# A change to a kernel

A Trainium2 kernel in raw Bass. Each change is traced through the code before it is run; then its result is given, and at the end why.

## The inputs

From the reference program:

~~~python
kernel_name = 'mk_conv_attn_hybrid_d2_conv_nhwc384_r4_b7fde9'
~~~

The reference program's inputs, by name, type and shape:

~~~text
x: float32 [16, 16, 16, 96]
L0_conv_qkv_w: float32 [288, 96]
L0_conv_qkv_b: float32 [288]
L0_conv_proj_w: float32 [96, 96]
L0_conv_proj_b: float32 [96]
L0_conv_logit_scale: float32 [12, 1, 1]
L0_conv_cpb_w1: float32 [128, 2]
L0_conv_cpb_b1: float32 [128]
L0_conv_cpb_w2: float32 [12, 128]
L1_attn_qkv_w: float32 [96, 288]
L1_attn_qkv_b: float32 [288]
L1_attn_proj_w: float32 [96, 96]
L1_attn_proj_b: float32 [96]
L1_attn_gate: float32 [96]
L1_ffn_gate_w: float32 [96, 4]
L1_ffn_gate_b: float32 [4]
L1_ffn_w1: float32 [4, 96, 384]
L1_ffn_b1: float32 [4, 384]
L1_ffn_w2: float32 [4, 384, 96]
L1_ffn_b2: float32 [4, 96]
~~~

## The kernel

This version passes the check below. Parts that the changes do not touch are left out, as marked.

~~~python
from contextlib import ExitStack
import numpy as np
import concourse.bass as bass
from concourse import mybir
F32 = mybir.dt.float32
F16 = mybir.dt.float16
BF16 = mybir.dt.bfloat16
F32R = mybir.dt.float32r
ALU = mybir.AluOpType
ACT = mybir.ActivationFunctionType
AX = mybir.AxisListType
B, HW, C = 16, 16, 96
T = HW * HW
# ... lines 14 to 17 left out
WIN, SHIFT = 8, 4
KEYS = 64
# ... lines 20 to 22 left out
NEAR = QBLOCK + BAND
# ... lines 24 to 34 left out
EXPERTS, TOP, HID = 4, 2, 384
# ... lines 36 to 40 left out
def build(nc, a, out):
    ctx = ExitStack()
    with ctx:
        def sb(name, shape, dt=F32):
            return ctx.enter_context(nc.sbuf_tensor(name, shape, dt))
        def sem(name):
            return ctx.enter_context(nc.semaphore(name))
# ... lines 48 to 69 left out
        band_f = sb("band_f", [P, 2, NEAR])
# ... lines 71 to 90 left out
        score_banks = [ctx.enter_context(nc.psum_tensor(f"score_banks{i}", [P, 2, 512], F32)) for i in range(2)]
        w1_loaded, w2_loaded, experts_loaded = sem("w1_loaded"), sem("w2_loaded"), sem("experts_loaded")
        tables_set, bias_split = sem("tables_set"), sem("bias_split")
        buffers = [attention_buffers(sb, layer) for layer in range(2)]
        s = locals()
        setup = loads_and_tables(nc, sb, sem, a, s)
        layers = [attention(nc, sb, sem, s, layer) for layer in range(2)]
        whole_program(nc, s, setup, layers, experts(nc, sb, sem, s, out))
# ... lines 99 to 120 left out
def set_once_pool(pool, nc, bufs, layer, done):
# ... lines 122 to 131 left out
    for v in vals:
        for g in range(2):
            rows = slice(g * KEYS, (g + 1) * KEYS)
            nc.gpsimd.memset(v[rows, :, :, g * vd + d:g * vd + d + 1], 1.0).then_inc(done, 1)
# ... lines 136 to 145 left out
def first_guess(act, nc, value, log, guess, ready, logged, guessed, part=0):
    act.wait_ge(*ready)
    nc.scalar.activation(log, value, ACT.Ln).then_inc(logged, 1)
    act.wait_ge(logged, part + 1)
    nc.scalar.activation(guess, log, ACT.Exp, scale=-0.5).then_inc(guessed, 1)
# ... lines 151 to 158 left out
def loads_and_tables(nc, sb, sem, a, s):
# ... lines 160 to 164 left out
    NREL = (2 * WIN - 1) ** 2
# ... lines 166 to 176 left out
    cpb_t = sb("cpb_t", [KEYS, NREL])
    cpb_x = sb("cpb_x", [KEYS, WIN, 2 * WIN - 1, WIN])
    bias_f = sb("bias_f", [KEYS, PAIRS0, KEYS])
    bias_k = sb("bias_k", [KEYS, PAIRS0, KEYS])
    slot_tail = sb("slot_tail", [P, 2, 2, SLOT0 - 3 * D0])
    logit = sb("logit", [P, HEADS0])
    col_dram = nc.dram_tensor("col_scratch", (HEADS0, WIN, (2 * WIN - 1) * WIN), F32)
    x_loaded = [sem(f"x_loaded{i}") for i in range(4)]
    perm_loaded = sem("perm_loaded")
    table_loaded, mask_loaded = sem("table_loaded"), sem("mask_loaded")
    weights_loaded = sem("weights_loaded")
    xT_ready, xT_copied, stats_ready = sem("xT_ready"), sem("xT_copied"), sem("gn_stats_ready")
    gn_step, gn_group, gn_sums = sem("gn_step"), sem("gn_group"), sem("gn_sums")
    cpb_mm, cpb_relu, cpb_exp, cpb_table, table_step = (sem("cpb_mm"), sem("cpb_relu"), sem("cpb_exp"),
                                                        sem("cpb_table"), sem("table_step"))
    col_stored, bias_loaded = sem("col_stored"), sem("bias_loaded")
    key_loaded, factor_set = sem("key_loaded"), sem("factor_set")
    half_set = sem("half_set")
    set_once, group_loaded, w_qkv1_loaded, w_proj1_loaded = (sem("set_once"), sem("group_loaded"),
                                                             sem("w_qkv1_loaded"), sem("w_proj1_loaded"))
    bias_rounded, tails_set = sem("bias_rounded"), sem("tails_set")
    gn_logged, gn_guessed, gn_newton_step = sem("gn_logged"), sem("gn_guessed"), sem("gn_newton_step")
# ... lines 199 to 206 left out
    wsq_ready, wsums_ready, wscale_step, wscale_pow = (sem("wsq_ready"), sem("wsums_ready"), sem("wscale_step"),
                                                       sem("wscale_pow"))
    scale_step, inv_step = sem("scale_step"), sem("inv_step")
    side = 2 * WIN - 1
    def group_sums(part):
        first, end = GROUP_PARTS[part]
        return bank[2 + part][0:C, 0:2 * (end - first)].rearrange("c (a b) -> c a b", a=2)
    def store_columns(eng):
        eng.wait_ge(cpb_table, 1)
        for half in range(2):
# ... lines 217 to 226 stand in the diff
        sp.dma_start(perm[:], a["permutations"]).then_inc(perm_loaded, 16)
        xv = token_pairs(a["x"])
        for i in range(4):
            part = slice(i * B // 4, (i + 1) * B // 4)
            sp.dma_start(x_pairs[:, part, :], xv[:, part, :]).then_inc(x_loaded[i], 16)
        sp.dma_start(s["w_qkv"][0][:], a["w_qkv0"]).then_inc(weights_loaded, 16)
        sp.dma_start(s["w_proj"][0][:], a["w_proj0"]).then_inc(weights_loaded, 16)
# ... lines 234 to 240 stand in the diff
        sp.dma_start(s["w2"][:], a["w2"]).then_inc(s["w2_loaded"], 16)
        sp.dma_start(s["earlier"][:], a["earlier"].partition_broadcast(P)).then_inc(s["experts_loaded"], 16)
    def gpsimd_program(pool):
        nc.gpsimd.memset(minus_half[:], -0.5).then_inc(half_set, 1)
        pool.dma_start(logit[:], a["logit_scale"].partition_broadcast(P)).then_inc(mask_loaded, 16)
        pool.dma_start(slot_tail[:], a["slot_tail"]).then_inc(mask_loaded, 16)
        pool.dma_start(s["band_f"][:], a["band_mask"]).then_inc(mask_loaded, 16)
        pool.wait_ge(half_set, 1)
        for layer in range(2):
            set_once_pool(pool, nc, s["buffers"][layer], layer, set_once)
        pool.wait_ge(set_once, SET_ONCE)
# ... lines 252 to 257 stand in the diff
    def scalar_program(act):
        act.dma_start(cpb_w1[:], a["cpb_w1"]).then_inc(table_loaded, 16)
        act.dma_start(rel_table[:], a["rel_table"]).then_inc(table_loaded, 16)
        act.dma_start(cpb_w2[:], a["cpb_w2"]).then_inc(table_loaded, 16)
        act.dma_start(group_avg[:], a["group_avg"]).then_inc(group_loaded, 16)
        act.preload_act_table_set("natural_log_exp_and_others")
        act.wait_ge(cpb_mm, 1)
        nc.scalar.activation(cpb_h[:], bank[3][:, 0:2 * NREL], ACT.Relu).then_inc(cpb_relu, 1)
        act.wait_ge(cpb_mm, 2)
        nc.scalar.activation(cpb_e[:], bank[2][0:KEYS, 0:NREL], ACT.Exp, scale=-1.0).then_inc(cpb_exp, 1)
    def scalar_logit(act):
        act.wait_ge(scale_step, 1)
        nc.scalar.activation(logit[:], logit[:], ACT.Exp).then_inc(scale_step, 1)
    def scalar_images(act, images):
        for b in images:
            act.wait_ge(xT_ready, b + 1)
            nc.scalar.activation(xT_all[:, b, :], score_banks[1][0:C, b % 2, 0:T], ACT.Copy).then_inc(xT_copied, 1)
    def scalar_group(act, part):
        u = slice(*GROUP_PARTS[part])
        first_guess(act, nc, gn_var[:, u], gn_log[:, u], gn_guess[:, u], (gn_step, 5 * part + 5), gn_logged, gn_guessed,
                    part)
    def scalar_bias(act):
        act.wait_ge(bias_loaded, 16 * WIN)
        nc.scalar.activation(s["bias_h"][0:KEYS, :], bias_f[:].rearrange("p h j -> p (h j)"),
                             ACT.Copy).then_inc(bias_rounded, 1)
    def scalar_key_factor(act):
        act.wait_ge(key_loaded, 16 * WIN)
        keys = bias_k[:].rearrange("k (t r) q -> k r t q", r=2)
        for r in range(2):
            nc.scalar.activation(s["key_factor"][r * KEYS:(r + 1) * KEYS, :, :], keys[:, r], ACT.Exp).then_inc(
                factor_set, 1)
    def tensor_program(pe):
        pe.wait_ge(table_loaded, 16 * 3)
        nc.tensor.matmul(bank[3][:, 0:2 * NREL], cpb_w1[:], rel_table[:], start=True, stop=True).then_inc(cpb_mm, 1)
        pe.wait_ge(perm_loaded, 16)
    def tensor_table(pe):
        pe.wait_ge(cpb_relu, 1)
        for half in range(2):
            rows = slice(half * KEYS // 2, (half + 1) * KEYS // 2)
            last = nc.tensor.matmul(bank[2][rows, 0:NREL], cpb_w2[:, rows], cpb_h[:, half * NREL:(half + 1) * NREL],
# ... lines 298 to 313 left out
        nc.tensor.matmul(group_sums(part), group_avg[:], gn_sum[:, :, slice(*GROUP_PARTS[part])], start=True,
                         stop=True).then_inc(gn_group, 1)
    def tensor_weight_sums(pe):
        pe.wait_ge(wsq_ready, 1)
        nc.tensor.matmul(score_banks[0][:, 0, 0:2 * C], ones97[:], wsq[:], start=True,
                         stop=True).then_inc(wsums_ready, 1)
    def vector_program(v):
# ... lines 321 to 337 stand in the diff
            nc.vector.bn_stats(stats[:, b, :], xT_all[:, b, :]).then_inc(stats_ready, 1)
    def vector_identities(v):
        v.wait_ge(perm_loaded, 16)
        v.tensor_copy(s["ident_bf"][:], ident)
        v.tensor_copy(s["ident_h"][:], ident)
        for part in range(2):
            rows = slice(part * KEYS, (part + 1) * KEYS)
            v.tensor_scalar(s["twice_ident"][rows, :].rearrange("p (w q) -> p w q", w=2),
                            perm[rows, 0, None, rows].to_broadcast([KEYS, 2, KEYS]), QK_SCALE0 * QK_SCALE0, None,
                            ALU.mult)
    def vector_tails(v):
        for k in range(2):
            tail = s["buffers"][0]["stacks"][k][:, :, 3 * D0:].rearrange("p (a h) e -> p a h e", a=2)
            v.tensor_copy(tail, slot_tail[:, k, :, None, :].to_broadcast([P, 2, HEADS0, SLOT0 - 3 * D0])).then_inc(
                tails_set, 1)
    def vector_weight_squares(v):
        v.wait_ge(w_qkv1_loaded, 16)
        v.tensor_tensor(wsq[:], w_qkv1[0:K1, 0:2 * C], w_qkv1[0:K1, 0:2 * C], ALU.mult).then_inc(wsq_ready, 1)
    def vector_head_scale(v):
        v.wait_ge(scale_step, 2)
        v.memset(head_scale[:, HEADS0:], QK_SCALE0)
        v.tensor_scalar(head_scale[:, 0:HEADS0], logit[:], QK_SCALE0, None, ALU.mult).then_inc(inv_step, 1)
# ... lines 360 to 386 left out
        u = slice(*GROUP_PARTS[part])
        newton_root(v, gn_scale[:, u], gn_var[:, u], gn_guess[:, u], gn_tmp[:, u], gn_guessed, gn_newton_step, part)
        v.scalar_tensor_tensor(gn_shift[:, u], gn_mean[:, u], -1.0, gn_scale[:, u], ALU.mult,
                               ALU.mult).then_inc(s["tables_set"], 1)
        v.wait_ge(s["tables_set"], part + 1)
    def vector_weight_max(v):
        v.wait_ge(wsums_ready, 1)
        v.tensor_reduce(wmax[:], score_banks[0][:, 0, 0:2 * C].rearrange("p (a c) -> p a c", a=2), AX.X,
                        ALU.max).then_inc(wscale_step, 1)
    def vector_second_attention(v):
        v.tensor_copy(s["band"][:], s["band_f"][:])
        v.wait_ge(w_proj1_loaded, 16)
        v.tensor_scalar(s["w_proj"][1][0:C, :], s["w_proj"][1][0:C, :], s["gate_vec"], None, ALU.mult)
        v.wait_ge(wscale_step, 1)
        v.tensor_scalar(wmax[:], wmax[:], float(K1), 1e-30, ALU.mult, ALU.max).then_inc(wscale_step, 1)
    def vector_bias_split(v):
        v.wait_ge(bias_rounded, 1)
        v.tensor_tensor(s["bias_h"][KEYS:P, :], bias_f[:].rearrange("p h j -> p (h j)"), s["bias_h"][0:KEYS, :],
                        ALU.subtract).then_inc(s["bias_split"], 1)
    def key_factor_ready(v):
        v.wait_ge(factor_set, 2)
    def vector_scales(v):
# ... lines 409 to 415 left out
        v.tensor_scalar(exp_scale1[:], exp_scale1[:], float(D1) ** -0.5, None, ALU.mult)
    def tables_ready(eng):
        eng.wait_ge(s["tables_set"], 1)
        eng.wait_ge(set_once, SET_ONCE + 2)
        eng.wait_ge(tails_set, 2)
    def weights_ready(pe):
        pe.wait_ge(weights_loaded, 16 * 2)
    return {"weight_scale": gpsimd_weight_scale, "act_key_factor": scalar_key_factor, "weight_max": vector_weight_max,
            "images_copied": tensor_images_copied, "act_images": scalar_images, "act_group": scalar_group, "act_logit": scalar_logit,
            "pe_images": tensor_images, "pe_table": tensor_table, "pe_group": tensor_group, "pe_weight_sums": tensor_weight_sums,
            "dve_images": vector_images, "dve_group_sums": vector_group_sums, "identities": vector_identities,
# ... lines 427 to 433 stand in the diff
def norm_statistics(v, s, q, part, image_done):
    u, step, P3 = slice(*NORM_PARTS[part]), q["ln_step"], 3 * part
    half, total, dif, var = s["ln_half"][:, u, :], s["ln_sum"][:, u], s["ln_dif"][:, u], s["ln_var"][:, u]
    v.wait_ge(image_done, NORM_PARTS[part][1] // PER_IMAGE)
    v.tensor_tensor(total, half[:, :, 1], half[:, :, 4], ALU.add)
    v.tensor_tensor(dif, half[:, :, 1], half[:, :, 4], ALU.subtract)
    v.tensor_tensor(var, half[:, :, 2], half[:, :, 5], ALU.add).then_inc(step, 1)
# ... lines 441 to 459 left out
def at_least(eng, semaphore, count):
    if not (isinstance(count, int) and count <= 0):
        eng.wait_ge(semaphore, count)
def attention(nc, sb, sem, s, layer):
# ... lines 464 to 471 left out
    half = heads // 2 * keys
# ... lines 473 to 488 left out
    probs = bufs["probs"]
    probsT = sb("probsT" + L, [P, pairs, P])
    rsum = sb("rsum" + L, [P, heads])
    o_tm = sb("o_tm" + L, [P, PER_IMAGE, C])
    xn_tm = sb("xn_tm" + L, [P, PER_IMAGE, C])
    qk_bank, v_bank, t_bank, o_bank = bank
    stackT_ps = t_bank[:].bitcast(F16)
    OT_AT = 128
    INPUT_AT = TILES3 * KEYS
    pair_of = [2 * (i % TILES3) + i // TILES3 for i in range(pairs)] if first else list(range(pairs))
    names = ("xn_ready", "xnT_ps", "xnT_ready", "qk_proj_ready", "v_proj_ready", "squares_ready", "squares_summed",
             "sumsq_ready", "log_ready", "guess_ready", "newton_step", "rnorm_ready", "qk_ready", "q_hi", "k_hi",
             "stack_ready", "stackT_ready", "qkT_ready", "v_ready", "row_group_done", "scores_ready",
             "negmax_ready", "shifted_ready", "probs_ready", "probsT_ready", "probsT_copied_a", "probsT_copied_b",
             "pv_ready", "rsum_ready", "o_ready", "oT_ready", "oT_copied", "proj_out_ready", "x_ready",
             "stat_ready", "ln_step", "ln_logged", "ln_guessed", "ln_newton_step")
    if first:
        names += ("w1_split", "w2_split", "w1_rounded", "w2_rounded")
    q = {n: sem(n + L) for n in names}
    def on(n):
        return not isinstance(n, int) or 0 <= n < UNITS
    def pe_stacks(pe, n, k):
        if on(n + 1):
            at_least(pe, q["stack_ready"], n + 2)
            st = stacks[(k + 1) % len(stacks)][:].rearrange("p h e -> p (h e)")
            for t in range(2 * TILES3):
                last = pe.transpose(stackT_ps[:, t * P:(t + 1) * P], st[:, t * P:(t + 1) * P], ident_h[:])
            last.then_inc(q["stackT_ready"], 1)
    def pe_bias(pe, n, k):
        if on(n):
            at_least(pe, q["probsT_copied_a"], n - 1)
            at_least(pe, q["probsT_copied_b"], n - 1)
            pe.matmul(score_banks[k][:, 0, 0:half], s["twice_ident"][:], s["bias_h"][:], start=True, stop=False,
                      skip_group_check=True)
    def pe_mask(pe, k):
        for g2 in range(2):
            Sg = score_banks[k][:, g2, 0:half]
# ... lines 526 to 528 left out
    def pe_products(pe, k, together):
        S = score_banks[k]
        for t in range(TILES3):
            for g in together:
                g2 = g // 2 if first else g
                rows = slice(slot * g, slot * (g + 1))
                at = (t * 2 + g % 2) * KEYS if first else t * keys
                for w in range(P // qrows):
                    k0 = w * KEYS if first else k * P + w * QBLOCK + FAR
                    last = pe.matmul(S[w * qrows:(w + 1) * qrows, g2, at:at + keys],
                                     qT[rows, t, w * qrows:(w + 1) * qrows], kT[rows, t, k0:k0 + keys],
                                     start=first and g == 2 and t == 0, stop=True, skip_group_check=True)
        return last
    def pe_first_row_groups(pe, n, k):
        if on(n):
            at_least(pe, q["qkT_ready"], n + 1)
            pe_products(pe, k, (0, 2)).then_inc(q["row_group_done"], 1)
    def pe_second_row_groups(pe, n, k):
        if on(n):
            at_least(pe, q["row_group_done"], n + 1)
            pe_products(pe, k, (1, 3)).then_inc(q["scores_ready"], 1)
    def pe_scores(pe, n, b, k):
        if on(n):
            if k == 0 and on(n + 2):
                at_least(pe, q["xnT_ready"], b + 2)
            at_least(pe, q["qkT_ready"], n + 1)
            pe_mask(pe, k)
            pe_products(pe, k, (0, 1)).then_inc(q["scores_ready"], 1)
    def buffer_of(k, odd, ahead):
        return vals[(2 * odd + k + ahead) % len(vals)]
    def pe_values(pe, n, b, k, odd):
        if on(n - 1):
            at_least(pe, q["probsT_copied_a"], n)
            if first:
                at_least(pe, q["probsT_copied_b"], n)
            at_least(pe, q["v_ready"], n)
# ... lines 565 to 569 left out
            for h2 in range(pairs):
                for w in range(P // qrows):
                    rows = slice(w * qrows, (w + 1) * qrows)
                    last = pe.matmul(o_bank[rows, pair_of[h2] * 2 * vd:(pair_of[h2] + 1) * 2 * vd],
                                     probsT[:, h2, rows], buffer_of(k, odd, -1)[:, w, pair_of[h2], :],
                                     start=True, stop=True)
            last.then_inc(q["pv_ready"], 1)
    def pe_project_qk(pe, n, b, k, x):
        if on(n + 2):
            at = halo + k * P
            if k == 0 and (first or not on(n)):
                at_least(pe, q["xnT_ready"], b + 2)
            at_least(pe, q["qk_ready"], n + 2)
            pe.matmul(qk_bank[:, 0:2 * C], x[:, at:at + P], w_qkv[:, 0:2 * C], start=True,
                      stop=True).then_inc(q["qk_proj_ready"], 1)
    def pe_shift(pe, n, k):
        if on(n):
            at_least(pe, q["negmax_ready"], n + 1)
            for g2 in range(2):
                Sg = score_banks[k][:, g2, 0:half].rearrange("p (h j) -> p h j", j=keys)
# ... lines 590 to 592 left out
            last.then_inc(q["shifted_ready"], 1)
    def pe_project_v(pe, u, k, x):
        if on(u):
            at_least(pe, q["v_ready"], u)
# ... lines 597 to 601 left out
            last.then_inc(q["v_proj_ready"], 1)
    def pe_output_transpose(pe, u, b):
        if on(u - 1):
            at_least(pe, q["o_ready"], u)
            to = o_bank[0:C, OT_AT:OT_AT + T]
            if first:
                quarters = to.rearrange("c (i a t) -> c i a t", i=PER_IMAGE, a=4)
                pe.transpose(quarters[:, :, 1:3, :], o_tm[:, 0, :], perm[:, 2, :])
                last = pe.transpose(quarters[:, :, 0:4:3, :], o_tm[:, 1, :], perm[:, 3, :])
            else:
                pairs_of = to.rearrange("c (i k j) -> c k j i", i=PER_IMAGE, k=PER_IMAGE)
# ... lines 613 to 623 left out
    def pe_probs_transpose(pe, u, k):
        if on(u):
            at_least(pe, q["probs_ready"], u + 1)
            for i in range(pairs):
                to = score_banks[k][:, i // TILES3, (i % TILES3) * P:(i % TILES3 + 1) * P]
                last = pe.transpose(to, probs[:, i * P:(i + 1) * P], ident)
            last.then_inc(q["probsT_ready"], 1)
    def pe_step(pe, b, k, odd, between=None):
# ... lines 632 to 655 left out
        if k == 1 and on(n + 3):
            at_least(pe, q["xn_ready"], b + 3)
            for i in range(PER_IMAGE):
                last = pe.transpose(score_banks[0][0:C, i, INPUT_AT:INPUT_AT + P], xn_tm[:, i, :], ident)
            last.then_inc(q["xnT_ps"], 1)
# ... lines 661 to 668 left out
    def act_values(act, n, k, odd):
        if on(n + 1):
            at_least(act, q["v_proj_ready"], n + 2)
            at_least(act, q["pv_ready"], n + 2 - len(vals))
            to = buffer_of(k, odd, 1)
# ... lines 674 to 676 left out
            for rows, windows in ((low, near), (high, far)):
                nc.scalar.activation(to[low, windows, :, 0:d], src[rows, :, :, 0:d], ACT.Copy)
                last = nc.scalar.activation(to[high, windows, :, vd:vd + d], src[rows, :, :, d:2 * d], ACT.Copy)
            last.then_inc(q["v_ready"], 1)
    def act_squares(act, n):
        if on(n + 2):
            at_least(act, q["qk_proj_ready"], n + 3)
            at_least(act, q["sumsq_ready"], n + 2)
            nc.scalar.activation(sq[:], qk_bank[:, 0:2 * C], ACT.Square).then_inc(q["squares_ready"], 1)
    def act_exp(act, n, k):
        if on(n):
            at_least(act, q["shifted_ready"], n + 1)
            if first:
                nc.scalar.activation(probs[:].rearrange("p (g c) -> p g c", g=2), score_banks[k][:, :, 0:half],
                                     ACT.Exp, scale=1.0 / (QK_SCALE0 * QK_SCALE0)).then_inc(q["probs_ready"], 1)
            else:
                nc.scalar.activation(probs[:].rearrange("p (t g j) -> p g t j", g=2, j=KEYS)[:, :, :, FAR:],
                                     score_banks[k][:, :, 0:half].rearrange("p g (t j) -> p g t j", j=keys),
                                     ACT.Exp, scale=s["exp_scale1"][:, 0:1]).then_inc(q["probs_ready"], 1)
    def act_transposed_stacks(act, n, k):
        if on(n + 1):
            at_least(act, q["stackT_ready"], n + 2)
# ... lines 699 to 701 left out
            nc.scalar.activation(kT[:, :, kcol:kcol + P], st[:, TILES3:2 * TILES3, :],
                                 ACT.Copy).then_inc(q["qkT_ready"], 1)
    def act_norm_guess(act, n):
        if on(n + 2):
            at_least(act, q["sumsq_ready"], n + 3)
            at_least(act, q["rnorm_ready"], n + 2)
            nc.scalar.activation(log_sum[:], sumsq[:], ACT.Ln).then_inc(q["log_ready"], 1)
            at_least(act, q["log_ready"], n + 3)
            nc.scalar.activation(guess[:], log_sum[:], ACT.Exp, scale=-0.5).then_inc(q["guess_ready"], 1)
    def act_copy_probs(act, u, k):
        if on(u):
            at_least(act, q["probsT_ready"], u + 1)
            if first:
                nc.scalar.activation(probsT[:, 0:TILES3, :].rearrange("p t e -> p (t e)"),
                                     score_banks[k][:, 0, 0:TILES3 * P], ACT.Copy).then_inc(q["probsT_copied_a"], 1)
            else:
                nc.scalar.activation(probsT[:].rearrange("p t e -> p (t e)"),
                                     score_banks[k][:, 0, 0:TILES3 * P], ACT.Copy).then_inc(q["probsT_copied_a"], 1)
# ... lines 720 to 735 left out
    def dve_max(v, n, k):
        if on(n):
            at_least(v, q["scores_ready"], n + 1)
            v.tensor_reduce(negmax[:].rearrange("p (g h) -> p g h", g=2),
                            score_banks[k][:, :, 0:half].rearrange("p g (h j) -> p g h j", j=keys), AX.X, ALU.max,
                            negate=True).then_inc(q["negmax_ready"], 1)
# ... lines 742 to 769 left out
    def dve_sum_squares(v, n):
        if on(n + 2):
            at_least(v, q["squares_ready"], n + 3)
            v.tensor_reduce(sumsq[:], sq[:].rearrange("p (h e) -> p h e", e=d), AX.X,
                            ALU.add).then_inc(q["squares_summed"], 1)
    def dve_bound_squares(v, n):
        if on(n + 2):
            at_least(v, q["squares_summed"], n + 3)
            v.scalar_tensor_tensor(sumsq[:], sumsq[:], 1e-24, s["inv_scale2"][:], ALU.max,
                                   ALU.mult).then_inc(q["sumsq_ready"], 1)
    def dve_scale(v, n):
        if on(n + 2):
            at_least(v, q["guess_ready"], n + 3)
            v.scalar_tensor_tensor(newton[:], guess[:], -0.5, guess[:], ALU.mult,
                                   ALU.mult).then_inc(q["newton_step"], 1)
            at_least(v, q["newton_step"], 2 * n + 5)
            v.tensor_tensor(newton[:], newton[:], sumsq[:], ALU.mult).then_inc(q["newton_step"], 1)
            at_least(v, q["newton_step"], 2 * n + 6)
            v.scalar_tensor_tensor(rnorm[:], newton[:], 1.5, guess[:], ALU.add,
                                   ALU.mult).then_inc(q["rnorm_ready"], 1)
            at_least(v, q["stack_ready"], n + 2)
            at_least(v, q["rnorm_ready"], n + 3)
            v.tensor_tensor(qk[:], qk_bank[:, 0:2 * C].rearrange("p (h e) -> p h e", e=d),
                            rnorm[:, :, None].to_broadcast([P, 2 * heads, d]), ALU.mult).then_inc(q["qk_ready"], 1)
    def dve_image(v, n, b, odd):
        if on(n + 3):
            at_least(v, q["v_proj_ready"], n + 1)
            v.tensor_scalar(xnT[0:C, odd * T:(odd + 1) * T], s["xT_all"][:, b + 2, :],
                            s["gn_scale"][:, bass.ds(b + 2, 1)], s["gn_shift"][:, bass.ds(b + 2, 1)],
                            ALU.mult, ALU.add).then_inc(q["xnT_ready"], 1)
    def dve_step(v, b, k, odd, between=None):
        n = 2 * b + k
        dve_max(v, n, k)
        if first:
# ... lines 804 to 807 left out
            if on(n - 1):
                at_least(v, q["probsT_ready"], n)
                v.tensor_tensor(probsT[:, TILES3:, :].rearrange("p t (w e) -> p t w e", w=2),
                                score_banks[1 - k][:, 1, 0:TILES3 * P].rearrange("p (t w e) -> p t w e", t=TILES3, w=2),
                                s["key_factor"][:, :, None, :].to_broadcast([P, TILES3, 2, KEYS]),
                                ALU.mult).then_inc(q["probsT_copied_b"], 1)
# ... lines 814 to 822 left out
        if on(n + 2):
            at_least(v, q["stack_ready"], n + 2)
            at_least(v, q["qk_proj_ready"], n + 3)
            v.tensor_tensor(qk[:].rearrange("p (a h) e -> p a (h e)", a=2),
                            qk_bank[:, 0:2 * C].rearrange("p (a e) -> p a e", a=2),
                            s["fac1"][:, :, None].to_broadcast([P, 2, C]), ALU.mult).then_inc(q["qk_ready"], 1)
# ... lines 829 to 831 left out
        if k == 1 and on(n + 3):
            at_least(v, q["v_proj_ready"], n + 3)
            at_least(v, q["xnT_ps"], b + 3)
            v.tensor_copy(xnT[0:C, halo:].rearrange("c (t i) -> c i t", i=PER_IMAGE),
                          score_banks[0][0:C, :, INPUT_AT:INPUT_AT + P]).then_inc(q["xnT_ready"], 1)
# ... lines 837 to 842 left out
    def normalise(v, img):
        at_least(v, q["xnT_ps"], img)
# ... lines 845 to 849 left out
        last.then_inc(q["xn_ready"], 1)
    ahead = 2
    def act_stacks(act, n, k):
        if on(n + ahead):
            stack = stacks[(k + ahead) % len(stacks)]
            at_least(act, q["qk_ready"], n + ahead + 1)
            at_least(act, q["stackT_ready"], n + ahead + 1 - len(stacks))
            nc.scalar.activation(stack[:, heads:, 0:2 * d].rearrange("p h (e d) -> p h e d", d=d),
                                 qk[:, heads:, None, :].to_broadcast([P, heads, 2, d]), ACT.Copy).then_inc(q["k_hi"], 1)
    def pool_step(pool, b, k, odd):
        n = 2 * b + k
        if on(n + ahead):
            stack = stacks[(k + ahead) % len(stacks)]
            at_least(pool, q["qk_ready"], n + ahead + 1)
            at_least(pool, q["stackT_ready"], n + ahead + 1 - len(stacks))
            nc.gpsimd.tensor_tensor(stack[:, 0:heads, 0:3 * d].rearrange("p h (e d) -> p h e d", d=d)[:, :, 0:3:2, :],
                                    qk[:, 0:heads, None, :].to_broadcast([P, heads, 2, d]),
                                    ones[:, 0:1, None, None].to_broadcast([P, heads, 2, d]),
                                    ALU.mult).then_inc(q["q_hi"], 1)
            at_least(pool, q["q_hi"], n + ahead + 1)
            nc.gpsimd.tensor_tensor(stack[:, 0:heads, d:2 * d], qk[:, 0:heads, :], stack[:, 0:heads, 0:d], ALU.subtract)
            at_least(pool, q["k_hi"], n + ahead + 1)
            nc.gpsimd.tensor_tensor(stack[:, heads:, 2 * d:3 * d], qk[:, heads:, :], stack[:, heads:, 0:d],
                                    ALU.subtract).then_inc(q["stack_ready"], 1)
# ... lines 874 to 881 left out
def steps(eng, step, first, end):
    for n in range(first, end):
        step(eng, n // 2, n % 2, n // 2 % 2)
def middle_steps(eng, step):
    with eng.Fori(1, (B - 2) // 2) as i:
        for odd in range(2):
            step(eng, 2 * i + odd, 0, odd)
            step(eng, 2 * i + odd, 1, odd)
def whole_program(nc, s, setup, layers, moe):
# ... lines 891 to 893 left out
    w1_split, w2_split = q0["w1_split"], q0["w2_split"]
    def pe_last_units(pe):
# ... lines 896 to 898 left out
        pe.wait_ge(q1["qk_ready"], N)
# ... lines 900 to 910 left out
        pe.wait_ge(q1["v_ready"], N)
        pe.wait_ge(s["experts_loaded"], 16)
        pe.wait_ge(s["w1_loaded"], 16 * 2)
        moe["pe_gates"](pe, 0)
        a1["pe_probs_transpose"](pe, N - 1, 1)
        moe["pe_gates"](pe, 1)
    with nc.Block() as block:
# ... lines 918 to 923 stand in the diff
            pool.wait_ge(s["w1_loaded"], 16 * 2)
            pool.wait_ge(s["w2_loaded"], 16)
            def pool_middle(pool, b, k, odd):
                a0["pool"](pool, b, k, odd)
                split_weights(nc, s, q0, 2 * b + k)
            middle_steps(pool, pool_middle)
            steps(pool, a0["pool"], N - 4, N - 2)
            pool.wait_ge(w1_split, MIDDLE)
            pool.wait_ge(w2_split, MIDDLE)
            steps(pool, a1["pool"], -3, 4)
            middle_steps(pool, a1["pool"])
            steps(pool, a1["pool"], N - 4, N)
            moe["pool"](pool)
        @block.sync
        def _(sp):
            setup["sync"](sp)
            moe["sync"](sp)
# ... lines 941 to 956 stand in the diff
            a0["dve_bound_squares"](v, -2)
            setup["weight_max"](v)
            a0["dve_scale"](v, -2)
            setup["dve_images"](v, range(7, 10))
            a0["dve_sum_squares"](v, -1)
            a0["dve_bound_squares"](v, -1)
            setup["bias_split"](v)
            a0["dve_image"](v, -1, -1, 1)
            a0["dve_scale"](v, -1)
            setup["dve_images"](v, range(10, 12))
            def last_images():
                setup["dve_images"](v, range(12, B))
# ... lines 969 to 979 left out
            setup["scales"](v)
# ... lines 981 to 1012 left out
            a1["dve_output"](v, N, B)
            moe["dve_count"](v)
            a1["dve_statistics"](v, N, B)
            a1["dve_residual"](v, N + 1, B)
            a1["dve_statistics"](v, N + 2, B + 1)
            moe["dve"](v, lambda: norm_statistics(v, s, qm, 1, q1["stat_ready"]))
        @block.scalar
        def _(act):
# ... lines 1021 to 1029 stand in the diff
            setup["act_images"](act, range(12, 14))
            a0["act_stacks"](act, -2, 0)
            setup["act_bias"](act)
            a0["act_squares"](act, -1)
            setup["act_images"](act, range(14, 15))
            a0["act_norm_guess"](act, -1)
            setup["act_images"](act, range(15, B))
            a0["act_transposed_stacks"](act, -1, 1)
# ... lines 1038 to 1053 left out
            moe["act_inputs"](act, 0)
            a1["act_exp"](act, N - 1, 1)
            moe["act_inputs"](act, 1)
            a1["act_copy_probs"](act, N - 1, 1)
            moe["act"](act)
        @block.tensor
        def _(pe):
# ... lines 1061 to 1069 stand in the diff
            setup["pe_weight_sums"](pe)
            setup["pe_images"](pe, range(12, 14))
            a0["pe"](pe, -1, 1, 1, lambda: setup["pe_images"](pe, range(14, B)))
            setup["images_copied"](pe)
            pe.wait_ge(s["bias_split"], 1)
            a0["pe_bias"](pe, 0, 0)
            steps(pe, a0["pe"], 0, 1)
# ... lines 1077 to 1082 left out
            pe.wait_ge(q0["qk_ready"], N)
            pe.wait_ge(q0["v_ready"], N)
# ... lines 1085 to 1104 left out
def split_weights(nc, s, q, n):
# ... lines 1106 to 1108 left out
    nc.gpsimd.tensor_tensor(s["w1_hi"][:, one], s["w1"][:, one], unit[0:K1, 0:1].to_broadcast([K1, SLICE1]),
                            ALU.mult).then_inc(q["w1_rounded"], 1)
    nc.gpsimd.tensor_tensor(hi[:, two], flat[:, two], unit[:, 0:1].to_broadcast([P, SLICE2]),
                            ALU.mult).then_inc(q["w2_rounded"], 1)
    at_least(nc.gpsimd, q["w1_rounded"], n - 3)
    nc.gpsimd.tensor_tensor(s["w1_lo"][:, one], s["w1"][:, one], s["w1_hi"][:, one],
                            ALU.subtract).then_inc(q["w1_split"], 1)
    at_least(nc.gpsimd, q["w2_rounded"], n - 3)
    nc.gpsimd.tensor_tensor(lo[:, two], flat[:, two], hi[:, two], ALU.subtract).then_inc(q["w2_split"], 1)
def is_chunk(c, number):
    return isinstance(c, int) and c == number
def experts(nc, sb, sem, s, out):
# ... lines 1121 to 1137 left out
    half = B // 2
    spread = [s["xT_all"][:, k * half:(k + 1) * half, :].rearrange("c (u a) (b p) -> c u (a b) p", u=CT, p=P)
# ... lines 1140 to 1154 left out
    names = ("ln_step", "ln_logged", "ln_guessed", "ln_newton_step", "xn_ready", "xn_pool_ready", "xT_ps",
# ... lines 1156 to 1159 left out
    q = {n: sem("moe_" + n) for n in names}
    spread_loaded = [sem(f"moe_spread_loaded{k}") for k in range(2)]
    stored = [sem(f"moe_stored{k}") for k in range(2)]
# ... lines 1163 to 1171 left out
    def pe_inputs(pe, c):
        if c < 2:
            pe.wait_ge(q["xn_ready"], c + 1)
# ... lines 1175 to 1180 left out
    def pe_gates(pe, c):
# ... lines 1182 to 1184 left out
        for j in range(CT):
            u = CT * c + j
            to = g_bank[:, u * EXPERTS:(u + 1) * EXPERTS]
            last = pe.matmul(to, xT[c % 2][:, j * P:(j + 1) * P], w_gate[:], start=True, stop=True)
# ... lines 1189 to 1266 left out
    def normalise(eng, vector, c, done, places=range(CT)):
# ... lines 1268 to 1294 left out
    def count_above(eng, ops, batch):
# ... lines 1296 to 1298 left out
        eng.wait_ge(q["rank_step"], R + 2)
        ops.tensor_tensor(ti, ti, earlier[:, None].to_broadcast([P, n, EXPERTS, EXPERTS]),
                          ALU.mult).then_inc(q["rank_step"], 1)
        eng.wait_ge(q["rank_step"], R + 3)
# ... lines 1303 to 1308 left out
    def dve_select(v, batch):
# ... lines 1310 to 1316 left out
        v.scalar_tensor_tensor(p, rank[:, u, :], float(TOP), p, ALU.is_lt, ALU.mult).then_inc(q["gate_step"], 1)
# ... lines 1318 to 1330 left out
    def dve_gates_T(v, batch):
        first, end = (CT * c for c in BATCHES[batch])
        rows = slice(0, EXPERTS * (end - first))
# ... lines 1334 to 1336 left out
        v.tensor_copy(gates_T[rows, :], out_bank[rows, 0:P]).then_inc(q["gates_T_ready"], 1)
# ... lines 1338 to 1343 left out
    def dve_weigh(v, c, k, e):
# ... lines 1345 to 1350 left out
        to = acc[k] if e == 0 else weighted
        v.scalar_tensor_tensor(to[:].rearrange("c (j p) -> c j p", p=P), y_bank[e % 2].rearrange("c (j p) -> c j p", p=P),
# ... lines 1353 to 1407 left out
    def chunks(eng, step):
        for c in range(4):
            step(eng, c, c % 2)
        with eng.Fori(2, CHUNKS // 2) as cc:
            step(eng, 2 * cc, 0)
            step(eng, 2 * cc + 1, 1)
# ... lines 1414 to 1479 left out
    def normalise_first(v, c, places=range(CT)):
        normalise(v, nc.vector, c, q["xn_ready"], places)
# ... lines 1482 to 1485 left out
def shape_constants():
    i = np.arange(P)
    perms = np.zeros((P, 4, P), np.float32)
# ... lines 1489 to 1491 left out
    perms[i, 1, ((r // WIN * 2 + c // WIN) * KEYS + r % WIN * WIN + c % WIN) // 2] = 1
    w, r, c = i // KEYS, i % KEYS // WIN, i % WIN
    wcol = (w * WIN + c + SHIFT) % HW
    for tile in range(PER_IMAGE):
        j = ((tile * WIN + r + SHIFT) % HW * HW + wcol) // 2
        quarter = j // 32 // 3 if tile else j // 32 - 1
        perms[i, 2 + tile, wcol % 2 * 64 + quarter * 32 + j % 32] = 1
    ch = np.arange(-(WIN - 1), WIN, dtype=np.float32)
    tab = np.stack(np.meshgrid(ch, ch, indexing="ij"), -1) / np.float32(WIN - 1) * np.float32(8)
    tab = np.sign(tab) * np.log2(np.abs(tab) + np.float32(1)) / np.float32(3)
    tab = tab[::-1, ::-1].reshape(-1, 2).astype(np.float32)
    rel = np.concatenate([tab.T, np.ones((1, tab.shape[0]), np.float32)])
    rel = np.concatenate([rel, rel[:, ::-1]], 1)
    region = np.zeros((HW, HW), np.int64)
    cuts = (slice(0, HW - WIN), slice(HW - WIN, HW - SHIFT), slice(HW - SHIFT, HW))
# ... lines 1507 to 1509 left out
    win = region.reshape(2, WIN, 2, WIN).transpose(0, 2, 1, 3).reshape(2, P)
    tail = np.zeros((P, 2, 2, SLOT0 - 3 * D0), np.float32)
# ... lines 1512 to 1517 left out
    back = (QBLOCK + i % QBLOCK)[:, None] - np.arange(KEYS)[None]
    seen = (back >= 0) & (back <= BAND)
    seen = np.stack([seen & ~((i < QBLOCK)[:, None] & (np.arange(KEYS) < QBLOCK)[None]), seen], 1)
    bmask = np.where(seen, 0.0, MASKED).astype(np.float32)[:, :, FAR:]
    group = np.arange(C) // (C // GROUPS)
    gavg = (group[:, None] == group[None]).astype(np.float32) / np.float32(2 * C // GROUPS)
    earlier = (np.arange(EXPERTS)[None] < np.arange(EXPERTS)[:, None]).astype(np.float32)
    return {"permutations": perms, "rel_table": rel, "slot_tail": tail, "band_mask": bmask, "group_avg": gavg,
            "earlier": earlier}
def kernel(x, L0_conv_qkv_w, L0_conv_qkv_b, L0_conv_proj_w, L0_conv_proj_b, L0_conv_logit_scale, L0_conv_cpb_w1,
# ... lines 1528 to 1531 left out
    cat = np.concatenate
    order = [4 * t + 2 * g + r for g in range(2) for t in range(TILES3) for r in range(2)]
    b0 = np.array(L0_conv_qkv_b)
    b0 = cat([b0[:C], np.zeros(C, np.float32), b0[2 * C:]])
    def rows(parts, count=P):
        parts = cat(parts)
        return cat([parts, np.zeros((count - len(parts), parts.shape[1]), np.float32)])
    gate = np.array(L1_attn_gate)[:, None]
    cpb_w2 = np.array(L0_conv_cpb_w2).T[:, order]
    apart = np.zeros((P, KEYS // 2 - PAIRS0), np.float32)
    arrays = {
        "x": np.array(x),
        "w_qkv0": rows([np.array(L0_conv_qkv_w).T, b0[None]]),
        "w_proj0": rows([np.array(L0_conv_proj_w).T, np.array(L0_conv_proj_b)[None]]),
        "w_qkv1": rows([np.array(L1_attn_qkv_w), np.array(L1_attn_qkv_b)[None]]),
        "w_proj1": cat([rows([np.array(L1_attn_proj_w), np.array(L1_attn_proj_b)[None]]), rows([gate])], 1),
        "logit_scale": np.array(L0_conv_logit_scale).reshape(HEADS0),
        "cpb_w1": cat([np.array(L0_conv_cpb_w1).T, np.array(L0_conv_cpb_b1)[None]]),
        "cpb_w2": cat([cpb_w2[:, 0:PAIRS0], apart, cpb_w2[:, PAIRS0:], apart], 1),
        "w1": cat([cat([np.array(L1_ffn_w1).transpose(1, 0, 2).reshape(C, EXPERTS * HID),
                        np.array(L1_ffn_b1).reshape(1, EXPERTS * HID)]),
                   cat([np.array(L1_ffn_gate_w), np.array(L1_ffn_gate_b)[None]]),
                   rows([np.array(L1_ffn_b2).T], K1)], 1),
        "w2": np.array(L1_ffn_w2).reshape(NH, P, C).transpose(1, 0, 2),
# ... lines 1556 to 1559 left out
    for name, value in arrays.items():
        feed["in_" + name] = np.ascontiguousarray(value)
# ... lines 1562 to 1566 left out
~~~

## The check

Each version is built for the chip and then run in the instruction-level simulator with its race detector on. The run must end, and the outputs must be finite and agree with the reference within bounds. A version can fail by a data race, a semaphore race, a deadlock, NaN or inf, wrong values, a read of memory that it has not written, or a refusal by the build. The simulator fills memory that was never written with NaN and refuses most reads of bytes that still belong to an earlier tile.

## Change 1, to the kernel above

~~~diff
--- before.py
+++ after.py
@@ -217,10 +217,10 @@
             rows = slice(half * KEYS // 2, half * KEYS // 2 + PAIRS0)
             eng.dma_start(col_dram.ap()[half * PAIRS0:(half + 1) * PAIRS0],
                           cpb_x[rows].rearrange("h i r c -> h i (r c)")).then_inc(col_stored, 16)
-    def load_bias(eng, half, to, loaded):
+    def load_bias(eng, half, to, loaded, rows=range(WIN)):
         eng.wait_ge(col_stored, 16 * 2)
         cols = col_dram.ap()[half * PAIRS0:(half + 1) * PAIRS0].rearrange("h i x -> i h x")
-        for r in range(WIN):
+        for r in rows:
             at = (WIN - 1 - r) * WIN
             eng.dma_start(to[r * WIN:(r + 1) * WIN, :, :], cols[:, :, at:at + KEYS]).then_inc(loaded, 16)
     def sync_program(sp):
@@ -234,7 +234,7 @@
         sp.dma_start(s["w_qkv"][1][:], a["w_qkv1"]).then_inc(w_qkv1_loaded, 16)
         sp.dma_start(s["w_proj_gate"][:], a["w_proj1"]).then_inc(w_proj1_loaded, 16)
         store_columns(sp)
-        load_bias(sp, 0, bias_f, bias_loaded)
+        load_bias(sp, 0, bias_f, bias_loaded, range(0, WIN // 2))
         load_bias(sp, 1, bias_k, key_loaded)
         sp.dma_start(s["w1"][0:C, :], a["w1"][0:C]).then_inc(s["w1_loaded"], 16)
         sp.dma_start(s["w1"][C:K1, :], a["w1"][C:K1]).then_inc(s["w1_loaded"], 16)
@@ -252,6 +252,8 @@
         for k in range(2):
             nc.gpsimd.memset(s["moe_xn"][k][:, :, C:K1], 1.0).then_inc(set_once, 1)
         pool.wait_ge(set_once, SET_ONCE + 2)
+    def gpsimd_bias(pool):
+        load_bias(pool, 0, bias_f, bias_loaded, range(WIN // 2, WIN))
     def gpsimd_weight_scale(pool):
         pool.wait_ge(wscale_step, 2)
         nc.gpsimd.tensor_tensor(fac1[:], wmax[:], minus_half[:, 0:2], ALU.pow).then_inc(wscale_pow, 1)
@@ -321,17 +323,20 @@
         v.memset(ones97[:], 1.0)
         for layer in range(2):
             set_once_vector(v, s["buffers"][layer], layer)
+    def vector_table_sum(v):
         v.wait_ge(cpb_exp, 1)
         v.tensor_scalar(cpb_e[:], cpb_e[:], 1.0, None, ALU.add).then_inc(table_step, 1)
+        v.wait_ge(mask_loaded, 16 * 3)
+        v.tensor_scalar(logit[:], logit[:], float(np.log(100.0)), None, ALU.min).then_inc(scale_step, 1)
+    def vector_table_reciprocal(v):
         v.wait_ge(table_step, 1)
         v.reciprocal(cpb_t[:], cpb_e[:]).then_inc(table_step, 1)
+    def vector_table_spread(v):
         whole = cpb_t[:]
         windows = bass.AP(tensor=whole.tensor, offset=whole.offset + WIN - 1,
                           ap=[list(whole.ap[0]), [-1, WIN], [side, side], [1, WIN]])
         v.wait_ge(table_step, 2)
         v.tensor_scalar(cpb_x[:], windows, 16.0, None, ALU.mult).then_inc(cpb_table, 1)
-        v.wait_ge(mask_loaded, 16 * 3)
-        v.tensor_scalar(logit[:], logit[:], float(np.log(100.0)), None, ALU.min).then_inc(scale_step, 1)
     def vector_images(v, images):
         for b in images:
             v.wait_ge(xT_copied, b + 1)
@@ -427,7 +432,8 @@
             "tails": vector_tails, "weight_squares": vector_weight_squares, "head_scale": vector_head_scale,
             "dve_group_variance": vector_group_variance, "dve_group_root": vector_group_root,
             "sync": sync_program, "pool": gpsimd_program, "act": scalar_program, "pe": tensor_program,
-            "dve": vector_program, "act_bias": scalar_bias, "bias_split": vector_bias_split, "scales": vector_scales,
+            "dve": vector_program, "table_sum": vector_table_sum, "table_reciprocal": vector_table_reciprocal,
+            "table_spread": vector_table_spread, "pool_bias": gpsimd_bias, "act_bias": scalar_bias, "bias_split": vector_bias_split, "scales": vector_scales,
             "second_attention": vector_second_attention, "key_factor_ready": key_factor_ready, "tables_ready": tables_ready, "weights_ready": weights_ready}
 GROUP_PARTS = ((0, 4), (4, B))
 NORM_PARTS = ((0, UNITS - 4 * PER_IMAGE), (UNITS - 4 * PER_IMAGE, UNITS))
@@ -918,6 +924,7 @@
         @block.gpsimd
         def _(pool):
             setup["pool"](pool)
+            setup["pool_bias"](pool)
             setup["tables_ready"](pool)
             steps(pool, a0["pool"], -2, 4)
             setup["weight_scale"](pool)
@@ -941,16 +948,19 @@
         @block.vector
         def _(v):
             setup["dve"](v)
+            setup["identities"](v)
+            setup["tails"](v)
+            setup["table_sum"](v)
             setup["dve_images"](v, range(0, 4))
             setup["dve_group_sums"](v, 0)
-            setup["identities"](v)
-            setup["dve_images"](v, range(4, 5))
+            setup["table_reciprocal"](v)
             setup["dve_group_variance"](v, 0)
-            setup["tails"](v)
-            setup["weight_squares"](v)
+            setup["table_spread"](v)
             setup["dve_group_root"](v, 0)
             setup["tables_ready"](v)
             steps(v, a0["dve"], -3, -2)
+            setup["weight_squares"](v)
+            setup["dve_images"](v, range(4, 5))
             setup["head_scale"](v)
             setup["dve_images"](v, range(5, 7))
             a0["dve_sum_squares"](v, -2)
@@ -1021,9 +1031,9 @@
             setup["act"](act)
             setup["act_images"](act, range(0, 5))
             setup["act_logit"](act)
-            setup["act_images"](act, range(5, 10))
+            setup["act_images"](act, range(5, 9))
             setup["act_group"](act, 0)
-            setup["act_images"](act, range(10, 12))
+            setup["act_images"](act, range(9, 12))
             setup["tables_ready"](act)
             a0["act_squares"](act, -2)
             a0["act_norm_guess"](act, -2)
@@ -1061,9 +1071,9 @@
             setup["pe"](pe)
             setup["pe_images"](pe, range(0, 2))
             setup["pe_table"](pe)
-            setup["pe_images"](pe, range(2, 9))
+            setup["pe_images"](pe, range(2, 7))
             setup["pe_group"](pe, 0)
-            setup["pe_images"](pe, range(9, 12))
+            setup["pe_images"](pe, range(7, 12))
             setup["tables_ready"](pe)
             setup["weights_ready"](pe)
             steps(pe, a0["pe"], -2, -1)
~~~

### Trace

1. The hunks, in order.
- `load_bias` gains `rows=range(WIN)`. It touches `col_dram`, its destination and its `loaded` semaphore.
- `sync_program` calls it for `bias_f` with rows 0..3 only. `bias_k` is unchanged.
- New `gpsimd_bias` loads rows 4..7 of `bias_f` on the Pool queue and increments `bias_loaded`.
- `vector_program` is cut after the `set_once_vector` calls. The rest becomes `vector_table_sum` (`cpb_e`, `logit`, `table_step`, `scale_step`, waits on `cpb_exp` and `mask_loaded`), `vector_table_reciprocal` (`cpb_t`) and `vector_table_spread` (`cpb_x`, `cpb_table`).
- The returned dict gains four names.
- The Pool block calls `pool_bias` before `tables_ready`.
- The Vector block runs identities, tails, table_sum, images 0..3, group_sums, reciprocal, variance, spread, root, tables_ready, step -3, weight_squares, image 4, head_scale.
- The Scalar block moves `act_group` from after image 9 to after image 8.
- The Tensor block moves `pe_group` from after image 8 to after image 6.

2. Split bias load. SP issues r = 0..3, giving 4 * 16 = 64, and Pool issues r = 4..7, giving another 64. The only printed wait is `act.wait_ge(bias_loaded, 16 * WIN)`, which is 128, the total of all eight transfers. Could 128 be met with one transfer unfinished? No. Each adds exactly 16 and no more are issued, so 128 needs all of them. Destinations are partitions 0..31 and 32..63, disjoint. The source offset for r = 7 is `at = 0` and for r = 0 is 56; 56 + 64 = 120 = 15 * 8, the width of `col_scratch`, so every access is in bounds. Pool's copy waits on `col_stored` 32, both stores, before it reads DRAM. The types match, float32 to float32. This part closes.

3. Pool blocking. `pool_bias` waits for `col_stored`, which SP issues after `cpb_table` 1, which Vector gives in `table_spread`. Does Vector need Pool work placed behind that wait? Before `table_spread` it needs `perm_loaded`, `cpb_exp`, `mask_loaded` 48, `xT_copied` 4 and `gn_group` 1. The three mask DMAs are issued in `gpsimd_program`, ahead of `pool_bias`. The `set_once` increments are also ahead of it. No cycle appears through Pool.

4. Scalar and Tensor order. PE issues images 0 and 1, then the table matmuls after `cpb_relu`. ACT then passes `cpb_mm` 2 and gives `cpb_exp`. Vector passes `table_sum` and gives `scale_step` 1, and ACT copies images 0..4. `act_logit` needs only `scale_step` 1, already due. Vector consumes images 0..3 and gives the group sums. PE reaches `pe_group(0)` after image 6, whose slot reuse needs earlier ACT copies, all ahead of `act_group`. ACT copies image 8 before `act_group(0)`, which needs `xT_ready` 9. PE issues image 8 after `pe_group(0)`, which needs Vector's sums over images 0..3. `act_group` then waits for `gn_step` 5 from the variance, which follows reciprocal and needs `gn_group` 1. All these producers stand earlier. The wait inside `tensor_images` is in left-out lines. No cycle shows in the printed ones.

5. Bank 2. `cpb_e` is read out of `bank[2]` by ACT, and `pe_group(0)` writes `bank[2]` through `group_sums(0)`. Vector still waits `cpb_exp` 1 in `table_sum` before the sums that feed `pe_group`, so the bank is free before it is rewritten. The exact wait of `pe_group` on the sums is left out. Vector's sums follow that wait in program order.

6. Table chain. `table_step` becomes 1 after the add and 2 after the reciprocal. The waits are 1 before reciprocal and 2 before spread. The work put between them does not use `table_step` in any printed line. `logit` is read by `table_sum` after `v.wait_ge(mask_loaded, 16 * 3)`. ACT waits for `scale_step` 1 and `head_scale` for 2. This closes.

7. Tails, moved ahead of the sum. `vector_tails` does `v.tensor_copy(tail, slot_tail[:, k, :, None, :]...)` and contains no wait. Who writes `slot_tail`, and what orders that write before this read? It is written by `pool.dma_start(slot_tail[:], a["slot_tail"]).then_inc(mask_loaded, 16)`. In the earlier order, `vector_program` ended with `v.wait_ge(mask_loaded, 16 * 3)` and tails ran much later, so that wait covered it. Now that wait sits in `vector_table_sum`, which the Vector block calls after `setup["tails"](v)`.

8. Could another wait cover it? Vector's stream before tails is the `ones97` memset, `set_once_vector` for two layers, and `vector_identities`. The identities wait only on `perm_loaded` 16, a transfer issued by SP, which has waited on nothing from Pool. The body of `set_once_vector` is left out, but it receives only `v`, a layer's buffers and the layer number, while `mask_loaded` is local to `loads_and_tables`. The Trainium skill's DMA page says transfers from different issuing engines interleave on the same 16 engines and only the full completion count shows the data landed. So `perm_loaded` proves nothing about `slot_tail`. The read and the DMA write are unordered.

9. Effect. `tails_set` reaches 2 as before, so nothing hangs. If the small DMA lands before the permutations transfer completes, the bytes happen to be right; if not, the copy takes unwritten NaN fill. Either way no edge connects the two accesses.

10. Other moved reads. `weight_squares` keeps its own `w_qkv1_loaded` wait. Its consumer `pe_weight_sums` waits for `wsq_ready`, and PE step -2 ahead of it needs `xnT_ready`, which Vector gives in step -3, before `weight_squares`; no cycle. Image 4 belongs to group part 1 (4..15) and its statistics still precede that group's sums. `band_f` is read in `second_attention`, far after `table_sum`. Identities keep their `perm_loaded` wait.

11. Weighing. Bias split, table chain and deadlock questions close on the printed lines. The `slot_tail` read before any wait on `mask_loaded` is missing its ordering on every schedule. An uninitialised read is possible only if the load is late, so a reported data race is the expected first failure.

Verdict before the run: it fails with a data race (chance of passing: 4 in 100).

### Result

The version failed with a data race.

~~~text
RaceCondition: Single-core race (core 0)
READ(slot_tail) without proper synchronization with prior op WRITE(slot_tail) that updates mask_loaded to 32, but this READ only waited on mask_loaded >= 0. The prior op is SDMA packets on SWDGE queue 0 (qPoolDynamic) engines 0,1,2,3,4,5,6,7,8,9,10,11,12,13,14,15 (#1 on engine 0).
Prior Instruction I-54 :  PL DMACopy out=[dt.float32@slot_tail_set:[[32, 128], [1, 32]]] in=[dt.float32@in_slot_tail_set:[[32, 128], [1, 32]]] queue=qPoolDynamic mode=Copy oob_is_err=True cce_op=AluOpType.bypass single_packet=False ant_dge_precooked=False  update:S[mask_loaded]+=16
Current Instruction I-602 : DVE TensorCopy out=[dt.float16@stack0_0_set+24:[[768, 128], [32, 24], [1, 8]]] in=[dt.float32@slot_tail_set:[[32, 128], [8, 2], [0, 12], [1, 8]]]  update:S[tails_set]++1
~~~

## Trying a fix

Steps 7 and 8 found it: I-602, the tails copy, reads `slot_tail` having waited on `mask_loaded` >= 0, while I-54 brings that semaphore to 32. `vector_tails` needs its own wait, for 48, because three DMAs share the count and 32 could mix their partial completions.

~~~diff
--- before.py
+++ after.py
@@ -352,4 +352,5 @@
                             ALU.mult)
     def vector_tails(v):
+        v.wait_ge(mask_loaded, 16 * 3)
         for k in range(2):
             tail = s["buffers"][0]["stacks"][k][:, :, 3 * D0:].rearrange("p (a h) e -> p a h e", a=2)
~~~

A count of 48 needs all three Pool transfers, so `slot_tail` has landed before either tail copy. Pool issues them behind no wait on Vector, so no cycle arises, and the later wait in `vector_table_sum` becomes redundant. The new order of the Vector block and the split bias load stay. The remaining risk is a second fault hidden by this one, in left-out waits or in `bias_loaded` being raised from two queues; the printed counts close. Chance of passing: 86 in 100.

The patched version stopped with an error in the simulator.

~~~text
RuntimeError: Attempt to update semaphore #125 bias_loaded in software dma but it must start at 0 and instead its value is 16
~~~

### A second try, on top of the first

The first fault is gone: the `slot_tail` race is no longer reported, and another fault that it hid now shows. The message says that a software DMA was to update `bias_loaded`, which must start at 0, and found 16. The change made two queues raise it: SP in `sync_program` for rows 0..3, Pool in `gpsimd_bias` for rows 4..7. Both wait for `col_stored` 32, and one SP transfer, 16, was counted before Pool's first. Step 2's total of 128 is right; the sharing is not. Pool's transfers need a semaphore that only Pool's DMAs raise. The build has none free for a new name, but `mask_loaded` is one: three transfers bring it to 48, and four more to 112. `scalar_bias` must then wait for `bias_loaded` 64 and `mask_loaded` 112.

~~~diff
--- before.py
+++ after.py
@@ -254,5 +254,5 @@
         pool.wait_ge(set_once, SET_ONCE + 2)
     def gpsimd_bias(pool):
-        load_bias(pool, 0, bias_f, bias_loaded, range(WIN // 2, WIN))
+        load_bias(pool, 0, bias_f, mask_loaded, range(WIN // 2, WIN))
     def gpsimd_weight_scale(pool):
         pool.wait_ge(wscale_step, 2)
@@ -280,5 +280,6 @@
                     part)
     def scalar_bias(act):
-        act.wait_ge(bias_loaded, 16 * WIN)
+        act.wait_ge(bias_loaded, 16 * (WIN // 2))
+        act.wait_ge(mask_loaded, 16 * (3 + WIN // 2))
         nc.scalar.activation(s["bias_h"][0:KEYS, :], bias_f[:].rearrange("p h j -> p (h j)"),
                              ACT.Copy).then_inc(bias_rounded, 1)
~~~

Pool's first update of `mask_loaded` is the `logit` load, at 0. The new increments come after `col_stored`, hence after `cpb_table` and Vector's printed waits for 48, so they cannot fill those counts early. 112 needs all seven Pool transfers and 64 all four from SP; no semaphore is added. A left-out wait on either name, or a rule against raising `mask_loaded` again from 48, would break this; a further hidden fault is also possible. Chance of passing: 84 in 100.

The patched version passed the check.

The run confirms the two mends together, on the simulator and not on a chip. They cure both faults and keep the split load. "The build has none free for a new name" is shown by neither printed run. That Pool's transfers need a semaphore which only Pool's DMAs raise is more than the message says: it asks that the value be 0 when the software DMA first updates it. Tails now also waits for `band_f`, which it does not read, giving up that overlap. The later `mask_loaded` wait in `vector_table_sum` is redundant and could go. No run tested the two hunks on `bias_f` apart.

## Why change 1 failed

In the kernel before the change, `vector_program` ran `v.wait_ge(mask_loaded, 16 * 3)` long before `setup["tails"](v)`, and queue order on Vector carried that wait over to tails. The rule is from the Trainium skill's DMA page: only the full completion count shows that data landed. A chip has the same unordered read and could copy stale bytes into the stacks (not run).

The second fault has another rule: a semaphore that a software DMA raises must be 0 when the first such DMA uses it. The Trainium skill's DMA page says the same of a DMA semaphore, and the second run's message enforces it. Before the change SP alone issued all eight `bias_f` loads, so no software DMA touched their semaphore.

Reusing `mask_loaded` is safe for the two printed waits for 48. An increment that a wait did not count is harmless when it is ordered after the wait. Pool's new loads follow `col_stored`, which follows `cpb_table`, which Vector gives after both of those waits.

The trace in hindsight. The verdict of a data race was right. Steps 7 and 8 decided it: tails has no wait, and `perm_loaded` says nothing about a transfer issued by Pool.

Step 9 is false in "if not, the copy takes unwritten NaN fill". A load that lands after the permutations complete but before the copy still gives right bytes, because the identity instructions run in between.

The message's ">= 0" settles the doubt over the left-out body of `set_once_vector`. Steps 4, 5 and 10 rested partly on left-out lines (`tensor_images`, the wait of `pe_group`, the later group sums); the patched version passed with those orders kept.

Step 2 is false in "This part closes", and step 11 repeats it for the bias split. The total of 128 is right, but of the semaphore the step asked only whether the count could be met early, not which kinds of queue raise it. The race on `slot_tail` hid that fault until the second run.

To carry over. When a wait moves into a later helper, check every reader that it covered without naming it, on that engine's new call order. When a load is split over a hardware and a software queue, check which queues raise its semaphore, and that it is still 0 at the first software DMA, as well as the total.
